# A change to a kernel

A Trainium2 kernel in Tile. Each change is traced through the code before it is run; then its result is given, and at the end why.

## The kernel

This version passes the check below. Parts that the changes do not touch are left out, as marked.

~~~python
import math
from contextlib import ExitStack
import concourse.bass as bass
import concourse.tile as tile
from concourse import mybir
from concourse._compat import with_exitstack
from concourse.masks import make_identity
F32 = mybir.dt.float32
BF16 = mybir.dt.bfloat16
I32 = mybir.dt.int32
AF = mybir.ActivationFunctionType
ALU = mybir.AluOpType
AX = mybir.AxisListType
PSUM = bass.MemoryType.PSUM
DRAM = bass.MemoryType.DRAM
P = 128
GN = 4
GE = 4
AHEAD = 3
TE = 18
UE = 6
EPS = 1e-5
SLOPE = 0.2
TOP_K = 2
CAPACITY_FACTOR = 1.25
@with_exitstack
def gnn_ffn_kernel(ctx: ExitStack, tc: tile.TileContext, x, src, dst, W, att_src, att_dst, bias,
                   g_gamma, g_beta, Wr, br, W1, b1, W2, b2, f_gamma, f_beta, out):
    nc = tc.nc
    N, D = x.shape
    E = src.shape[0]
    H, C = att_src.shape
    HC = H * C
    NX, _, F = W1.shape
    KD = D // P
    KF = F // P
    KH = HC // P
    C1 = C + 1
    MW = H * C1
    TW = MW + H
    NT = -(-N // P)
    NA = (NT + 1) * P
    groups = [list(range(t, min(t + GN, NT))) for t in range(0, NT, GN)]
    def rows(t):
        return min(P, N - t * P)
    ctx.enter_context(tc.manual_schedule())
    keep = ctx.enter_context(tc.tile_pool(name="keep", bufs=1))
    dram = ctx.enter_context(tc.tile_pool(name="dram", bufs=1, space=DRAM))
    table = dram.tile([N, TW], F32, name="table")
    target = dram.tile([N, 2 * H], F32, name="target")
    x1 = dram.tile([N, D], F32, name="x1")
    acc = [dram.tile([NA, MW], F32, name=f"acc{i}") for i in range(2)]
    def node_rows(t2d, ts, w):
        full = [t for t in ts if rows(t) == P]
        got = []
        if full:
            a = t2d[full[0] * P:(full[-1] + 1) * P, 0:w]
            got.append((P, 0, len(full), a.rearrange("(c p) d -> p c d", p=P)))
        if len(full) < len(ts):
            t = ts[-1]
            a = t2d[t * P:t * P + rows(t), 0:w]
            got.append((rows(t), len(full), len(ts), a.rearrange("(c p) d -> p c d", c=1)))
        return got
    def spans(ts):
        full = [t for t in ts if rows(t) == P]
        got = [(P, 0, len(full))] if full else []
        if len(full) < len(ts):
            got.append((rows(ts[-1]), len(full), len(ts)))
        return got
    def across(v, n):
# ... lines 71 to 128 stand in the diff
    nc.gpsimd.iota(i_pj, pattern=[[1, P]], base=0, channel_multiplier=-1)
    i_p = keep.tile([P, 1], I32, name="i_p")
    nc.gpsimd.iota(i_p, pattern=[[1, 1]], base=0, channel_multiplier=1)
    pcol = keep.tile([P, 1], F32, name="pcol")
    nc.vector.tensor_copy(pcol, i_p)
    eps = keep.tile([P, 1], F32, name="eps")
    nc.vector.memset(eps, EPS)
    ones_c = keep.tile([P, 1], F32, name="ones_c")
    nc.vector.memset(ones_c, 1.0)
    ones_r = keep.tile([1, P], F32, name="ones_r")
    nc.vector.memset(ones_r, 1.0)
    def moments(pool, mv, ts, get):
        bn = pool.tile([P, GN, 6], F32, name="bn")
        for j, t in enumerate(ts):
            r = rows(t)
            nc.vector.bn_stats(bn[:r, j, :], get(j, r))
            nc.vector.bn_aggr(mv[:r, j, :], bn[:r, j, :])
    def inverse_std(pool, rstd, mv, ts):
        std = pool.tile([P, GN], F32, name="std")
        for r, c0, c1 in spans(ts):
            nc.scalar.activation(std[:r, c0:c1], mv[:r, c0:c1, 1], AF.Sqrt, bias=eps[:r])
            nc.vector.reciprocal(rstd[:r, c0:c1], std[:r, c0:c1])
# ... lines 151 to 229 stand in the diff
        a = [pool.tile([P, GN, MW], F32, name=f"a{i}") for i in range(2)]
        for a_s, a_d in zip(a, sources):
            if a_d is not None:
                for r, c0, c1, a_r in node_rows(a_d, ts, MW):
                    nc.sync.dma_start(a_s[:r, c0:c1, :], a_r)
        xc = pool.tile([P, GN, D + 1], F32, name="xc")
        for r, c0, c1, a_r in node_rows(x, ts, D):
            nc.sync.dma_start(xc[:r, c0:c1, :D], a_r)
        return a[0], a[1], xc
    def nodes(pool, pm, a0, xc, ts):
        t0 = ts[0]
        den = pool.tile([P, GN, H], F32, name="den")
        for r, c0, c1 in spans(ts):
            av = a0[:r, c0:c1, :].rearrange("p t (h c) -> p t h c", h=H)
            nc.vector.tensor_scalar(den[:r, c0:c1, :], av[:, :, :, C], 1e-16, None, op0=ALU.add)
            nc.vector.reciprocal(den[:r, c0:c1, :], den[:r, c0:c1, :])
        yield
        o = pool.tile([P, GN, D], F32, name="o")
        ob = pool.tile([P, GN, D], F32, name="ob")
        for r, c0, c1 in spans(ts):
            n = c1 - c0
            av = a0[:r, c0:c1, :].rearrange("p t (h c) -> p t h c", h=H)
            nc.vector.tensor_tensor(
                o[:r, c0:c1, :].rearrange("p t (h c) -> p t h c", h=H), av[:, :, :, :C],
                den[:r, c0:c1, :, None].to_broadcast([r, n, H, C]), ALU.mult)
            nc.vector.tensor_add(ob[:r, c0:c1, :], o[:r, c0:c1, :],
                                 vec["bias"][:r, None, :].to_broadcast([r, n, D]))
        yield
        mv = pool.tile([P, GN, 2], F32, name="mvc")
        moments(pool, mv, ts, lambda j, r: ob[:r, j, :])
        yield
        rstd = pool.tile([P, GN], F32, name="rstdc")
        off = pool.tile([P, GN], F32, name="offc")
        inverse_std(pool, rstd, mv, ts)
        for r, c0, c1 in spans(ts):
            nc.vector.scalar_tensor_tensor(off[:r, c0:c1], mv[:r, c0:c1, 0], -1.0,
                                           rstd[:r, c0:c1], op0=ALU.mult, op1=ALU.mult)
        for j, t in enumerate(ts):
            r = rows(t)
            nc.scalar.activation(o[:r, j, :], ob[:r, j, :], AF.Identity, bias=off[:r, j:j + 1],
                                 scale=rstd[:r, j:j + 1])
        yield
        for r, c0, c1 in spans(ts):
            n = c1 - c0
            nc.vector.tensor_mul(ob[:r, c0:c1, :], o[:r, c0:c1, :],
                                 vec["gg"][:r, None, :].to_broadcast([r, n, D]))
            nc.vector.tensor_add(o[:r, c0:c1, :], ob[:r, c0:c1, :],
                                 vec["gb"][:r, None, :].to_broadcast([r, n, D]))
        yield
        mv2 = pool.tile([P, GN, 2], F32, name="mv2")
        for r, c0, c1 in spans(ts):
            nc.vector.scalar_tensor_tensor(
                xc[:r, c0:c1, :D], o[:r, c0:c1, :], 0.0, xc[:r, c0:c1, :D],
                op0=ALU.max, op1=ALU.add)
        moments(pool, mv2, ts, lambda j, r: xc[:r, j, :D])
        yield
        rstd2 = pool.tile([P, GN], F32, name="rstd2")
        inverse_std(pool, rstd2, mv2, ts)
        for r, c0, c1 in spans(ts):
            nc.vector.tensor_copy(stat[:r, t0 + c0:t0 + c1, 0], mv2[:r, c0:c1, 0])
            nc.vector.tensor_copy(stat[:r, t0 + c0:t0 + c1, 1], rstd2[:r, c0:c1])
            nc.vector.tensor_copy(xc[:r, c0:c1, D], mv2[:r, c0:c1, 0])
        for j, t in enumerate(ts):
            r = rows(t)
            nc.tensor.matmul(pm, stat[:r, t, 1:2], xc[:r, j, :], start=(t == 0),
                             stop=(t == NT - 1))
        for r, c0, c1, a in node_rows(x1, ts, D):
            nc.sync.dma_start(a, xc[:r, c0:c1, :D])
    def token_mean(pool, pm):
        sm = pool.tile([1, D + 1], F32, name="sm")
        nc.vector.tensor_copy(sm, pm)
        nc.vector.tensor_scalar(mean, sm[:, :D], sm[:, D:], 1.0 / N, op0=ALU.subtract,
                                op1=ALU.mult)
    CT = TE * P
# ... lines 304 to 364 stand in the diff
            nc.gpsimd.indirect_dma_start(
# ... lines 366 to 382 stand in the diff
        units = [(t, k0) for t in range(NT) for k0 in range(0, TE, UE)]
        with tc.tile_pool(name="pw", bufs=2) as pw, \
                tc.tile_pool(name="pwg", bufs=AH + 2) as pwg, \
                tc.tile_pool(name="pcw", bufs=2) as pcw, \
                tc.tile_pool(name="psb", bufs=1, space=PSUM) as psb, \
                tc.tile_pool(name="psa2", bufs=2, space=PSUM) as psa2, \
                tc.tile_pool(name="psw", bufs=2, space=PSUM) as psw, \
                tc.tile_pool(name="psc", bufs=1, space=PSUM) as psc:
            pm = psc.tile([1, D + 1], F32, name="pm")
            got, ohT, oh, ad, ms, po, group = {}, {}, {}, {}, {}, {}, {}
            def gather(u):
                t, k0 = u
                got[u] = pwg.tile([P, UE, TW], F32, name="rows_w")
                for k in range(UE):
                    nc.gpsimd.indirect_dma_start(
                        out=got[u][:, k, :], out_offset=None, in_=table,
                        in_offset=bass.IndirectOffsetOnAxis(ap=src_c[:, k0 + k, t:t + 1], axis=0))
            def across_rows(u):
                t, k0 = u
                pb_ = psb.tile([P, UE * P], F32, name="pb_")
                for o in range(0, UE * P, 512):
                    n = min(512, UE * P - o)
                    nc.tensor.matmul(pb_[:, o:o + n], ident_b[:, t:t + 1].to_broadcast([P, P]),
                                     wrow_b[:, k0 * P + o:k0 * P + o + n], start=True, stop=True)
                ohT[u] = pw.tile([P, UE * P], BF16, name="ohT", bufs=3)
                nc.vector.tensor_scalar(ohT[u], pb_, pcol, None, op0=ALU.is_equal)
            def targets(u):
                t, k0 = u
                ad[u] = psa2.tile([P, UW + UE * H], F32, name="ad")
                for k in range(UE):
                    nc.tensor.matmul(ad[u][:, k * (6 * H + 1):(k + 1) * (6 * H + 1)],
                                     ohT[u][:, k * P:(k + 1) * P], t3_all[:, t, :],
                                     start=True, stop=True)
                del ohT[u]
            def weights(u):
                rs = got[u]
                av = ad[u][:, :UW].rearrange("p (k v) -> p k v", k=UE)
                adv = pw.tile([P, UE, 2 * H], F32, name="adv")
                nc.vector.tensor_reduce(
                    adv, av[:, :, :6 * H].rearrange("p k (s v) -> p k v s", s=3), AX.X, ALU.add)
                z = pw.tile([P, UE, H], F32, name="zw")
                nc.vector.tensor_add(z, rs[:, :, MW:], adv[:, :, :H])
                z2 = pw.tile([P, UE, H], F32, name="z2w")
                nc.vector.scalar_tensor_tensor(z2, z, SLOPE, z, op0=ALU.mult, op1=ALU.max)
                z3 = pw.tile([P, UE, H], F32, name="z3w")
                nc.vector.tensor_sub(z3, z2, adv[:, :, H:])
                nc.scalar.activation(
                    ad[u][:, UW:].rearrange("p (k h) -> p k h", h=H), z3, AF.Exp)
            def edge_rows(u):
                av = ad[u][:, :UW].rearrange("p (k v) -> p k v", k=UE)
                oh[u] = pw.tile([P, UE, P], F32, name="oh", bufs=3)
                nc.vector.tensor_tensor(oh[u], jrow[:, None, :].to_broadcast([P, UE, P]),
                                        av[:, :, 6 * H:].to_broadcast([P, UE, P]), ALU.is_equal)
            def messages(u):
                ms[u] = pw.tile([P, UE, MW], F32, name="ms", bufs=3)
                pe = ad.pop(u)[:, UW:].rearrange("p (k h) -> p k h", h=H)
                nc.vector.tensor_tensor(
                    ms[u].rearrange("p t (h c) -> p t h c", h=H),
                    got.pop(u)[:, :, :MW].rearrange("p t (h c) -> p t h c", h=H),
                    pe[:, :, :, None].to_broadcast([P, UE, H, C1]), ALU.mult)
            def sums(u):
                t, k0 = u
                if k0 == 0:
                    po[t] = psw.tile([P, MW], F32, name="po_w")
                m, e = ms.pop(u), oh.pop(u)
# ... lines 448 to 452 left out
                g, j, r = t // GN, t % GN, rows(t)
                a0, a1, _ = group[g]
                nc.vector.tensor_add(a0[:r, j, :], po.pop(t)[:r], a1[:r, j, :])
# ... lines 456 to 462 left out
            for n in range(U + 1):
                if n + AH < U:
                    gather(units[n + AH])
                if n < U:
                    t, k0 = units[n]
                    if k0 == 0 and t % GN == 0:
                        group[t // GN] = node_tiles(pcw, groups[t // GN], None, table)
# ... lines 470 to 477 left out
                if n:
                    t, k0 = units[n - 1]
                    sums(units[n - 1])
                    if k0 + UE >= TE and t == groups[t // GN][-1]:
                        a0, _, xc = group.pop(t // GN)
                        running.append(nodes(pcw, pm, a0, xc, groups[t // GN]))
                running = [g for g in running if next(g, running) is None]
            while running:
                running = [g for g in running if next(g, running) is None]
            token_mean(pcw, pm)
    def by_scatter():
        with tc.tile_pool(name="pb1", bufs=1) as pb1, tc.tile_pool(name="pbg", bufs=AHEAD + 2) as pbg, \
                tc.tile_pool(name="pb", bufs=2) as pb, \
                tc.tile_pool(name="pss", bufs=2, space=PSUM) as pss, \
                tc.tile_pool(name="pso", bufs=4, space=PSUM) as pso:
            for ts in groups:
                for r, c0, c1, a in node_rows(target, ts, 2 * H):
                    nc.scalar.dma_start(a, tg_all[:r, ts[0] + c0:ts[0] + c1, :])
            per = NA // P
            zero = pb1.tile([P, 9 * MW], F32, name="zero")
            nc.gpsimd.memset(zero, 0.0)
            acc1 = acc[1].rearrange("(p k) d -> p (k d)", p=P)
            for k in range(0, per, 9):
                n = min(9, per - k) * MW
                nc.scalar.dma_start(acc1[:, k * MW:k * MW + n], zero[:, :n])
            nc.scalar.dma_start(acc[0][N:N + P, :], zero[:, :MW])
            for ts in groups:
                tc0 = pb.tile([P, GN, MW], F32, name="tc0")
                for (r, c0, c1, a), (_, _, _, a_o) in zip(node_rows(table, ts, MW),
                                                          node_rows(acc[0], ts, MW)):
                    nc.scalar.dma_start(tc0[:r, c0:c1, :], a)
                    nc.scalar.dma_start(a_o, tc0[:r, c0:c1, :])
            before = pb1.tile([P, P], F32, name="before")
            nc.vector.tensor_scalar(before, i_pj, 0.0, None, op0=ALU.is_lt)
            spare = pb1.tile([P, 1], F32, name="spare")
            nc.vector.tensor_scalar(spare, pcol, float(N), None, op0=ALU.add)
            TM = E // P
            ET = E - TM * P
            TA = TM + (1 if ET else 0)
            src_i = pb1.tile([P, TA], I32, name="src_g")
            dst_i = pb1.tile([P, TA], I32, name="dst_g")
            for t_i, e in ((src_i, src), (dst_i, dst)):
                if TM:
                    nc.scalar.dma_start(t_i[:, :TM], e[0:TM * P].rearrange("(p t) -> p t", p=P))
                if ET:
                    nc.scalar.dma_start(t_i[:ET, TM:TA], e[TM * P:E].rearrange("(p t) -> p t", t=1))
            dst_f = pb1.tile([P, TA], F32, name="dst_f")
            to_spare = pb1.tile([P, TA], F32, name="to_spare")
            for r, c0, c1 in ((P, 0, TM), (ET, TM, TA)):
                if r and c1 > c0:
                    nc.vector.tensor_copy(dst_f[:r, c0:c1], dst_i[:r, c0:c1])
                    nc.vector.tensor_scalar(to_spare[:r, c0:c1], dst_f[:r, c0:c1], -1.0, spare[:r],
                                            op0=ALU.mult, op1=ALU.add)
            egroups = [(P, list(range(t, min(t + GE, TM)))) for t in range(0, TM, GE)]
# ... lines 532 to 534 left out
            def gather(g, k):
# ... lines 536 to 538 left out
                if k == 0:
                    got[g] = (pbg.tile([P, GE, TW], F32, name="rows_s"),
                              pbg.tile([P, GE, 2 * H], F32, name="rows_t"))
                for to, table_, idx in ((got[g][0], table, src_i), (got[g][1], target, dst_i)):
                    nc.gpsimd.indirect_dma_start(
                        out=to[:r, k, :], out_offset=None, in_=table_,
                        in_offset=bass.IndirectOffsetOnAxis(ap=idx[:r, ts[k]:ts[k] + 1], axis=0))
            eq, where = {}, {}
            def equal_targets(g):
                r, ts = egroups[g]
                n, t0 = len(ts), ts[0]
                ps = pss.tile([P, GE, P], F32, name="ps")
                for k, t in enumerate(ts):
                    nc.tensor.transpose(ps[:, k, :r], dst_f[:r, t:t + 1].to_broadcast([r, P]),
                                        ident[:r, :r])
                eq[g] = pb.tile([P, GE, P], F32, name="eq", bufs=3)
                nc.vector.tensor_tensor(eq[g][:r, :n, :r], ps[:r, :n, :r],
                                        dst_f[:r, t0:t0 + n, None].to_broadcast([r, n, r]),
                                        ALU.is_equal)
                eb = pb.tile([P, GE, P], F32, name="eb")
                nc.vector.tensor_tensor(eb[:r, :n, :r], eq[g][:r, :n, :r],
                                        before[:r, None, :r].to_broadcast([r, n, r]), ALU.mult)
                cnt = pb.tile([P, GE], F32, name="cnt")
                nc.vector.tensor_reduce(cnt[:r, :n], eb[:r, :n, :r], AX.X, ALU.add)
                off = pb.tile([P, GE], F32, name="off")
                nc.vector.scalar_tensor_tensor(off[:r, :n], cnt[:r, :n], 0.0,
                                               to_spare[:r, t0:t0 + n], op0=ALU.is_gt, op1=ALU.mult)
                where[g] = pb.tile([P, GE], I32, name="where", bufs=3)
                nc.vector.tensor_tensor(where[g][:r, :n], off[:r, :n], dst_f[:r, t0:t0 + n], ALU.add)
            sums = {}
            def messages(g):
                r, ts = egroups[g]
                n = len(ts)
                rs, rt = got.pop(g)
                z = pb.tile([P, GE, H], F32, name="ze")
                nc.vector.tensor_add(z[:r, :n], rs[:r, :n, MW:], rt[:r, :n, :H])
                z2 = pb.tile([P, GE, H], F32, name="z2")
                nc.vector.scalar_tensor_tensor(z2[:r, :n], z[:r, :n], SLOPE, z[:r, :n],
                                               op0=ALU.mult, op1=ALU.max)
# ... lines 578 to 581 left out
                ms = pb.tile([P, GE, MW], F32, name="ms")
                nc.vector.tensor_tensor(
                    ms[:r, :n].rearrange("p t (h c) -> p t h c", h=H),
                    rs[:r, :n, :MW].rearrange("p t (h c) -> p t h c", h=H),
                    pe[:r, :n, :, None].to_broadcast([r, n, H, C1]), ALU.mult)
                sums[g] = pb.tile([P, GE, MW], F32, name="sums", bufs=3)
                e = eq.pop(g)
                for k in range(n):
                    po = pso.tile([P, MW], F32, name="po")
                    nc.tensor.matmul(po[:r], e[:r, k, :r], ms[:r, k, :], start=True, stop=True)
                    nc.scalar.copy(sums[g][:r, k, :], po[:r])
            def scatter(g, k):
# ... lines 594 to 596 left out
                nc.gpsimd.indirect_dma_start(
                    out=acc[ts[k] % 2],
                    out_offset=bass.IndirectOffsetOnAxis(ap=where[g][:r, k:k + 1], axis=0),
                    in_=sums[g][:r, k, :], in_offset=None, compute_op=ALU.add)
# ... lines 601 to 604 left out
            for g in range(len(egroups)):
# ... lines 606 to 612 left out
                del sums[g], where[g]
        with tc.tile_pool(name="pgc", bufs=2) as pgc, \
                tc.tile_pool(name="psg", bufs=1, space=PSUM) as psc:
            pm = psc.tile([1, D + 1], F32, name="pm")
            for ts in groups:
                a0, a1, xc = node_tiles(pgc, ts, *acc)
                for r, c0, c1 in spans(ts):
                    nc.vector.tensor_add(a0[:r, c0:c1, :], a0[:r, c0:c1, :], a1[:r, c0:c1, :])
                for _ in nodes(pgc, pm, a0, xc, ts):
                    pass
            token_mean(pgc, pm)
    ordered = nc.values_load(in_order, min_val=0, max_val=1)
# ... lines 625 to 628 left out
    first.close()
    w1s = keep.tile([P, TOP_K, KD, F], F32, name="w1s")
# ... lines 631 to 633 left out
    with tc.tile_pool(name="pr", bufs=1) as pr, tc.tile_pool(name="psr", bufs=1, space=PSUM) as psr:
        def row(name, *shape):
            return pr.tile([1, *shape], F32, name=name)
        p_mean = psr.tile([P, KD], F32, name="p_mean")
        for d in range(KD):
            nc.tensor.matmul(p_mean[:, d:d + 1], mean[:, d * P:(d + 1) * P], ones_r[:, 0:1],
                             start=True, stop=True)
        mean_c = pr.tile([P, KD], F32, name="mean_c")
        nc.vector.tensor_copy(mean_c, p_mean)
        p_lg = psr.tile([1, NX], F32, name="p_lg")
        for d in range(KD):
            nc.tensor.matmul(p_lg, mean_c[:, d:d + 1], Wr_sb[:, d, :],
                             start=(d == 0), stop=(d == KD - 1))
        lg = row("lg", NX)
        nc.vector.tensor_add(lg, p_lg, br_sb)
        def softmax(v, name):
            mx, sh, ex, sm, rc, res = (row(f"{name}{i}", n) for i, n in enumerate((1, NX, NX, 1, 1, NX)))
            nc.vector.tensor_reduce(mx, v, AX.X, ALU.max)
            nc.vector.tensor_scalar(sh, v, mx, None, op0=ALU.subtract)
            nc.scalar.activation(ex, sh, AF.Exp)
            nc.vector.tensor_reduce(sm, ex, AX.X, ALU.add)
            nc.vector.reciprocal(rc, sm)
            nc.vector.tensor_scalar(res, ex, rc, None, op0=ALU.mult)
            return res
        rw = softmax(lg, "sa")
        capacity = float(math.ceil(N * CAPACITY_FACTOR / NX))
        load = row("load", NX)
        nc.vector.tensor_scalar(load, rw, float(N), 1e-30, op0=ALU.mult, op1=ALU.max)
        il = row("il", NX)
        nc.vector.reciprocal(il, load)
        sc = row("sc", NX)
        nc.vector.tensor_scalar(sc, il, capacity, 1.0, op0=ALU.mult, op1=ALU.min)
        rs = row("rs", NX)
        nc.vector.tensor_mul(rs, rw, sc)
        v = softmax(rs, "sb")
        i_ej = pr.tile([1, NX, NX], I32, name="i_ej")
        nc.gpsimd.iota(i_ej, pattern=[[-1, NX], [1, NX]], base=0, channel_multiplier=0)
        earlier = row("earlier", NX, NX)
        nc.vector.tensor_scalar(earlier, i_ej, 0.0, None, op0=ALU.is_lt)
        i_e = pr.tile([1, NX], I32, name="i_e")
        nc.gpsimd.iota(i_e, pattern=[[1, NX]], base=0, channel_multiplier=0)
        number = row("number", NX)
        nc.vector.tensor_copy(number, i_e)
        vj = v[:, None, :].to_broadcast([1, NX, NX])
        ve = v[:, :, None].to_broadcast([1, NX, NX])
        gt, same, tied, ahead = (row(n, NX, NX) for n in ("gt", "same", "tied", "ahead"))
        nc.vector.tensor_tensor(gt, vj, ve, ALU.is_gt)
        nc.vector.tensor_tensor(same, vj, ve, ALU.is_equal)
        nc.vector.tensor_mul(tied, same, earlier)
        nc.vector.tensor_add(ahead, gt, tied)
        rank = row("rank", NX)
        nc.vector.tensor_reduce(rank, ahead, AX.X, ALU.add)
        oh = row("oh", TOP_K + 1, NX)
        prod = row("prod", 2 * TOP_K, NX)
        for k in range(TOP_K):
            nc.vector.tensor_scalar(oh[:, k, :], rank, float(k), None, op0=ALU.is_equal)
            nc.vector.tensor_mul(prod[:, k, :], oh[:, k, :], number)
            nc.vector.tensor_mul(prod[:, TOP_K + k, :], oh[:, k, :], v)
        ew = row("ew", 2 * TOP_K)
        nc.vector.tensor_reduce(ew, prod, AX.X, ALU.add)
        df, ed, dn = row("df", 1), row("ed", 1), row("dn", 1)
        nc.vector.tensor_sub(df, ew[:, 3:4], ew[:, 2:3])
        nc.scalar.activation(ed, df, AF.Exp)
        nc.vector.tensor_scalar(dn, ed, 1.0, None, op0=ALU.add)
        nc.vector.reciprocal(ew[:, 2:3], dn)
        nc.vector.tensor_mul(ew[:, 3:4], ed, ew[:, 2:3])
        wd = row("wd", NX)
        nc.vector.tensor_scalar(wd, oh[:, 0, :], ew[:, 2:3], None, op0=ALU.mult)
        nc.vector.scalar_tensor_tensor(oh[:, 2, :], oh[:, 1, :], ew[:, 3:4], wd,
                                       op0=ALU.mult, op1=ALU.add)
# ... lines 704 to 707 left out
        for w_s, w_d, kn in ((w1s, W1, KD), (w2s, W2, KF)):
            flat = w_d.rearrange("e r c -> (e r) c")
            for k in range(TOP_K):
                at = pr.tile([P, 1], F32, name="at", bufs=2)
                nc.vector.scalar_tensor_tensor(at, ewc[:, k:k + 1], float(kn * P), pcol,
                                               op0=ALU.mult, op1=ALU.add)
                for c in range(kn):
                    ix = pr.tile([P, 1], I32, name="ix", bufs=4)
                    nc.vector.tensor_scalar(ix, at, float(c * P), None, op0=ALU.add)
                    nc.gpsimd.indirect_dma_start(
                        out=w_s[:, k, c, :], out_offset=None, in_=flat,
                        in_offset=bass.IndirectOffsetOnAxis(ap=ix, axis=0))
        for k in range(TOP_K):
            nc.vector.tensor_scalar(w2s[:, k], w2s[:, k], ewc[:, TOP_K + k:TOP_K + k + 1], None,
                                    op0=ALU.mult)
# ... lines 723 to 728 left out
        for c in range(KF):
            nc.tensor.matmul(p_b1[:, c, :], b1_sb[:, c * P:(c + 1) * P], ohc[:, :TOP_K],
# ... lines 731 to 733 left out
        nc.vector.tensor_copy(wdc, ohc[:, TOP_K:].to_broadcast([NX, P]))
        p_b2 = psr.tile([P, D], F32, name="p_b2")
        nc.tensor.matmul(p_b2, wdc, b2_sb, start=True, stop=True)
        nc.vector.tensor_copy(b2w, p_b2)
    with tc.tile_pool(name="pd", bufs=2) as pd, \
            tc.tile_pool(name="pst", bufs=2, space=PSUM) as pst, \
            tc.tile_pool(name="psh", bufs=3, space=PSUM) as psh, \
            tc.tile_pool(name="psy", bufs=2, space=PSUM) as psy:
        ready = {}
        def tokens(i):
            ts = groups[i]
            if i + 2 < len(groups):
                xg[i + 2] = load_rows(pd, "xd", x1, groups[i + 2], 4)
            xd = xg[i]
            xf = pd.tile([P, GN, D], F32, name="xf")
            for j, t in enumerate(ts):
                r = rows(t)
                nc.vector.tensor_scalar(xf[:r, j, :], xd[:r, j, :], stat[:r, t, 0:1],
                                        stat[:r, t, 1:2], op0=ALU.subtract, op1=ALU.mult)
            xT = pd.tile([P, KD, GN * P], F32, name="xfT")
            for d in range(KD):
                pT = pst.tile([P, GN * P], F32, name="pTd")
                n = 0
                for j, t in enumerate(ts):
                    r = rows(t)
                    nc.tensor.transpose(pT[:, n:n + r], xf[:r, j, d * P:(d + 1) * P], ident[:r, :r])
                    n += r
                nc.vector.tensor_copy(xT[:, d, :n], pT[:, :n])
            xb = pd.tile([P, GN, D], F32, name="xb")
            for r, c0, c1 in spans(ts):
# ... lines 764 to 766 left out
        xg = {i: load_rows(pd, "xd", x1, ts, 4) for i, ts in enumerate(groups[:2])}
        tokens(0)
        for i, ts in enumerate(groups):
            xd = xg.pop(i)
            xT, xb, n = ready.pop(i)
            hT = pd.tile([P, TOP_K * KF, GN * P], F32, name="hT")
            for k in range(TOP_K):
                for c in range(KF):
                    ph = psh.tile([P, GN * P], F32, name="phd")
# ... lines 776 to 785 left out
                py = psy.tile([P, D], F32, name="py")
# ... lines 787 to 790 left out
            mv = pd.tile([P, GN, 2], F32, name="mvd")
            rstd = pd.tile([P, GN], F32, name="rstdd")
# ... lines 793 to 829 left out
~~~

## The check

Each version is built for the chip and then run in the instruction-level simulator with its race detector on. The run must end, and the outputs must be finite and agree with the reference within bounds. A version can fail by a data race, a semaphore race, a deadlock, NaN or inf, wrong values, a read of memory that it has not written, or a refusal by the build. The simulator fills memory that was never written with NaN and refuses most reads of bytes that still belong to an earlier tile. Tile gives a tile its slot at its first write; tiles of one tag take their slots in the order in which the code first writes them, while other ready work may be reordered; a deadlock over slots is found when the kernel is built.

## Change 1, to the kernel above

~~~diff
--- before.py
+++ after.py
@@ -71,58 +71,60 @@
         return bass.AP(tensor=v.tensor, offset=v.offset, ap=[[0, P], [1, n]])
     first = ExitStack()
     once = first.enter_context(tc.tile_pool(name="once", bufs=1))
-    W_sb = once.tile([P, KD, HC], F32, name="W_sb")
-    nc.sync.dma_start(W_sb, W.rearrange("(k p) f -> p k f", p=P))
+    early = ExitStack()
+    pa1 = early.enter_context(tc.tile_pool(name="pa1", bufs=1))
+    W_sb = pa1.tile([P, KD, HC], F32, name="W_sb")
+    nc.scalar.dma_start(W_sb, W.rearrange("(k p) f -> p k f", p=P))
+    att_c = pa1.tile([P, 2, KH], F32, name="att_c")
+    for s, att in enumerate((att_src, att_dst)):
+        with nc.allow_non_contiguous_dma(reason="one value of each row"):
+            nc.scalar.dma_start(att_c[:, s, :], bass.AP(tensor=att.tensor, offset=att.offset,
+                                                        ap=[[1, P], [P, KH]]))
     def load_rows(pool, name, of, ts, bufs):
         got = pool.tile([P, GN, D], F32, name=name, bufs=bufs)
         for r, c0, c1, a in node_rows(of, ts, D):
             nc.sync.dma_start(got[:r, c0:c1, :], a)
         return got
-    attbd = once.tile([P, KH, 2 * H], F32, name="attbd")
-    nc.vector.memset(attbd, 0.0)
-    for s, att in enumerate((att_src, att_dst)):
-        for h in range(H):
-            k, r = divmod(h * C, P)
-            nc.scalar.dma_start(attbd[r:r + C, k, s * H + h:s * H + h + 1],
-                                att[h, :].rearrange("(c o) -> c o", o=1))
+    pa = early.enter_context(tc.tile_pool(name="pa", bufs=3))
+    xg = {i: load_rows(pa, "xa", x, ts, 5) for i, ts in enumerate(groups[:4])}
     CE = -(-E // P)
     CE += -CE % 16
     NC_ = -(-E // CE)
     last_n = E - (NC_ - 1) * CE
     FAR = 2 * N + 2 * P
-    drow_i = once.tile([P, CE], I32, name="drow_i")
+    drow_i = pa1.tile([P, CE], I32, name="drow_i")
     nc.gpsimd.memset(drow_i, FAR)
     at = 0
     while at < NC_ - 1:
         n = NC_ - 1 - at
         n = n - n % 16 if n > 16 else n
-        nc.scalar.dma_start(drow_i[at:at + n, :],
-                            dst[at * CE:(at + n) * CE].rearrange("(p t) -> p t", p=n))
+        nc.sync.dma_start(drow_i[at:at + n, :],
+                          dst[at * CE:(at + n) * CE].rearrange("(p t) -> p t", p=n))
         at += n
-    nc.scalar.dma_start(drow_i[at:at + 1, :last_n],
-                        dst[at * CE:E].rearrange("(p t) -> p t", p=1))
-    ends_i = once.tile([P, 4], I32, name="ends_i")
+    nc.sync.dma_start(drow_i[at:at + 1, :last_n],
+                      dst[at * CE:E].rearrange("(p t) -> p t", p=1))
+    ends_i = pa1.tile([P, 4], I32, name="ends_i")
     nc.gpsimd.memset(ends_i, FAR)
     nc.gpsimd.memset(ends_i[:, 1:2], 0)
     with nc.allow_non_contiguous_dma(reason="one target of each row"):
         for col, at, row0, n in ((0, 0, 0, NC_), (1, CE - 1, 0, NC_ - 1), (1, E - 1, NC_ - 1, 1),
                                  (2, CE, 0, NC_ - 1), (3, CE - 1, 0, NC_ - 1)):
             if n:
-                nc.scalar.dma_start(ends_i[row0:row0 + n, col:col + 1],
-                                    bass.AP(tensor=dst.tensor, offset=dst.offset + at,
-                                            ap=[[CE, n], [1, 1]]))
+                nc.sync.dma_start(ends_i[row0:row0 + n, col:col + 1],
+                                  bass.AP(tensor=dst.tensor, offset=dst.offset + at,
+                                          ap=[[CE, n], [1, 1]]))
     vec = {}
     for name, v in (("bias", bias), ("gg", g_gamma), ("gb", g_beta), ("fg", f_gamma), ("fb", f_beta)):
         vec[name] = keep.tile([P, D], F32, name=f"v_{name}")
-        nc.scalar.dma_start(vec[name], across(v, D))
+        nc.sync.dma_start(vec[name], across(v, D))
     Wr_sb = keep.tile([P, KD, NX], F32, name="Wr_sb")
-    nc.scalar.dma_start(Wr_sb, Wr.rearrange("(k p) e -> p k e", p=P))
+    nc.sync.dma_start(Wr_sb, Wr.rearrange("(k p) e -> p k e", p=P))
     br_sb = keep.tile([1, NX], F32, name="br_sb")
-    nc.scalar.dma_start(br_sb, br.rearrange("(o e) -> o e", o=1))
+    nc.sync.dma_start(br_sb, br.rearrange("(o e) -> o e", o=1))
     b1_sb = keep.tile([NX, F], F32, name="b1_sb")
-    nc.scalar.dma_start(b1_sb, b1)
+    nc.sync.dma_start(b1_sb, b1)
     b2_sb = keep.tile([NX, D], F32, name="b2_sb")
-    nc.scalar.dma_start(b2_sb, b2)
+    nc.sync.dma_start(b2_sb, b2)
     ident = keep.tile([P, P], F32, name="ident")
     make_identity(nc, ident)
     i_pj = once.tile([P, P], I32, name="i_pj")
@@ -151,79 +153,145 @@
     def norm_stats(pool, mv, rstd, ts, get):
         moments(pool, mv, ts, get)
         inverse_std(pool, rstd, mv, ts)
+    ad_all = pa1.tile([P, NT, 2 * H], F32, name="ad_all")
+    nc.gpsimd.memset(ad_all[:, NT - 1, :], 0.0)
     tg_all = once.tile([P, NT, 2 * H], F32, name="tg_all")
     t3_all = once.tile([P, NT, 6 * H + 1], BF16, name="t3_all")
-    nc.gpsimd.memset(t3_all, 0.0)
     prow = once.tile([P, 1], F32, name="prow")
     nc.vector.tensor_scalar(prow, pcol, 1.0, None, op0=ALU.add)
-    nc.vector.tensor_copy(t3_all[:, :, 6 * H], prow.to_broadcast([P, NT]))
-    with tc.tile_pool(name="pa", bufs=3) as pa, tc.tile_pool(name="pa1", bufs=1) as pa1, \
-            tc.tile_pool(name="psa", bufs=2, space=PSUM) as psa:
-        WT = pa1.tile([P, KH, D], F32, name="WT")
+    nc.gpsimd.tensor_copy(t3_all[:, :, 6 * H], prow.to_broadcast([P, NT]))
+    psa = early.enter_context(tc.tile_pool(name="psa", bufs=2, space=PSUM))
+    attbd = pa1.tile([P, KH, 2 * H], F32, name="attbd")
+    nc.vector.memset(attbd, 0.0)
+    for h in range(H):
+        k, r = divmod(h * C, P)
+        nc.vector.tensor_copy(attbd[r:r + C, k, h:2 * H:H], att_c[r:r + C, :, k])
+    WT = pa1.tile([P, KH, D], F32, name="WT")
+    for k in range(KH):
+        pw = psa.tile([P, 2, D], F32, name="pT")
+        for d in range(KD):
+            nc.tensor.transpose(pw[:, 0, d * P:(d + 1) * P], W_sb[:, d, k * P:(k + 1) * P], ident)
+        nc.vector.tensor_copy(WT[:, k, :], pw[:, 0, :])
+    WE = pa1.tile([P, KD, HC + 2 * H], F32, name="WE")
+    nc.vector.tensor_copy(WE[:, :, :HC], W_sb)
+    for d in range(KD):
+        pw = psa.tile([P, 2, D], F32, name="pT")
         for k in range(KH):
-            pw = psa.tile([P, D], F32, name="pT")
+            nc.tensor.matmul(pw[:, 0, :2 * H], WT[:, k, d * P:(d + 1) * P], attbd[:, k, :],
+                             start=(k == 0), stop=(k == KH - 1))
+        nc.vector.tensor_copy(WE[:, d, HC:], pw[:, 0, :2 * H])
+    pairs = [list(range(t, min(t + 2, NT))) for t in range(0, NT, 2)]
+    PG = GN // 2
+    tbs, xns, xTs, stats = {}, {}, {}, {}
+    def row_stats(q):
+        if q >= len(pairs):
+            return
+        g, ts = q // PG, groups[q // PG]
+        if q % PG == 0:
+            if g not in xg:
+                xg[g] = load_rows(pa, "xa", x, ts, 5)
+            stats[g] = (pa.tile([P, GN, 2], F32, name="mv"), pa.tile([P, GN], F32, name="rstd"),
+                        pa.tile([P, GN, 6], F32, name="bn"))
+        mv, rstd, bn = stats[g]
+        for t in pairs[q]:
+            r, j = rows(t), t % GN
+            nc.vector.bn_stats(bn[:r, j, :], xg[g][:r, j, :])
+            nc.vector.bn_aggr(mv[:r, j, :], bn[:r, j, :])
+        if pairs[q][-1] == ts[-1]:
+            inverse_std(pa, rstd, mv, ts)
+    def normed(q):
+        if q >= len(pairs):
+            return
+        g = q // PG
+        mv, rstd, _ = stats[g]
+        xns[q] = pa.tile([P, 2, D], F32, name="xn")
+        for i, t in enumerate(pairs[q]):
+            r, j = rows(t), t % GN
+            nc.vector.tensor_scalar(xns[q][:r, i, :], xg[g][:r, j, :], mv[:r, j, 0:1],
+                                    rstd[:r, j:j + 1], op0=ALU.subtract, op1=ALU.mult)
+        if pairs[q][-1] == groups[g][-1]:
+            del stats[g], xg[g]
+            if g + 4 < len(groups):
+                xg[g + 4] = load_rows(pa, "xa", x, groups[g + 4], 5)
+    def transposed(q):
+        if q >= len(pairs):
+            return
+        pT = psa.tile([P, 2, D], F32, name="pT")
+        xn = xns.pop(q)
+        for i, t in enumerate(pairs[q]):
+            r = rows(t)
             for d in range(KD):
-                nc.tensor.transpose(pw[:, d * P:(d + 1) * P], W_sb[:, d, k * P:(k + 1) * P], ident)
-            nc.vector.tensor_copy(WT[:, k, :], pw)
-        WE = pa1.tile([P, KD, HC + 2 * H], F32, name="WE")
-        nc.vector.tensor_copy(WE[:, :, :HC], W_sb)
-        for d in range(KD):
-            pw = psa.tile([P, 2 * H], F32, name="pw")
-            for k in range(KH):
-                nc.tensor.matmul(pw, WT[:, k, d * P:(d + 1) * P], attbd[:, k, :],
-                                 start=(k == 0), stop=(k == KH - 1))
-            nc.vector.tensor_copy(WE[:, d, HC:], pw)
-        xg = {i: load_rows(pa, "xa", x, ts, 4) for i, ts in enumerate(groups[:3])}
-        for i, ts in enumerate(groups):
-            if i + 3 < len(groups):
-                xg[i + 3] = load_rows(pa, "xa", x, groups[i + 3], 4)
-            xa = xg.pop(i)
-            mv = pa.tile([P, GN, 2], F32, name="mv")
-            rstd = pa.tile([P, GN], F32, name="rstd")
-            norm_stats(pa, mv, rstd, ts, lambda j, r: xa[:r, j, :])
-            tb = pa.tile([P, GN, TW], F32, name="tb")
-            ad = pa.tile([P, GN, 2 * H], F32, name="ad")
-            tg = tg_all[:, ts[0]:ts[-1] + 1, :]
-            t3 = t3_all[:, ts[0]:ts[-1] + 1, :6 * H]
-            z = pa.tile([P, GN, H], F32, name="z")
-            for j, t in enumerate(ts):
-                r = rows(t)
-                xn = pa.tile([P, D], F32, name="xn")
-                nc.vector.tensor_scalar(xn[:r], xa[:r, j, :], mv[:r, j, 0:1], rstd[:r, j:j + 1],
-                                        op0=ALU.subtract, op1=ALU.mult)
-                pT = psa.tile([P, D], F32, name="pT")
-                for d in range(KD):
-                    nc.tensor.transpose(pT[:, d * P:d * P + r], xn[:r, d * P:(d + 1) * P],
-                                        ident[:r, :r])
-                xT = pa.tile([P, KD, P], F32, name="xT")
-                nc.scalar.copy(xT[:, :, :r], pT.rearrange("p (d q) -> p d q", d=KD)[:, :, :r])
-                ph = psa.tile([P, HC + 2 * H], F32, name="ph")
-                for d in range(KD):
-                    nc.tensor.matmul(ph[:r], xT[:, d, :r], WE[:, d, :],
-                                     start=(d == 0), stop=(d == KD - 1))
-                nc.scalar.copy(
-                    tb[:r, j, :MW].rearrange("p (h c) -> p h c", h=H)[:, :, :C],
-                    ph[:r, :HC].rearrange("p (h c) -> p h c", h=H))
-                nc.vector.tensor_copy(ad[:r, j, :], ph[:r, HC:])
+                nc.tensor.transpose(pT[:, i, d * P:d * P + r], xn[:r, i, d * P:(d + 1) * P],
+                                    ident[:r, :r])
+        xTs[q] = pa.tile([P, 2, KD, P], F32, name="xT")
+        pv = pT.rearrange("p i (d q) -> p i d q", d=KD)
+        for r, c0, c1 in spans(pairs[q]):
+            nc.scalar.copy(xTs[q][:, c0:c1, :, :r], pv[:, c0:c1, :, :r])
+    def products(q):
+        g, ts = q // PG, groups[q // PG]
+        if q % PG == 0:
+            tbs[g] = pa.tile([P, GN, TW], F32, name="tb")
+        tb = tbs[g]
+        ph = psa.tile([P, 2, 512], F32, name="ph")
+        xT = xTs.pop(q)
+        for i, t in enumerate(pairs[q]):
+            r = rows(t)
+            for d in range(KD):
+                nc.tensor.matmul(ph[:r, i, :HC + 2 * H], xT[:, i, d, :r], WE[:, d, :],
+                                 start=(d == 0), stop=(d == KD - 1))
+        t0 = pairs[q][0]
+        j0 = t0 % GN
+        for r, c0, c1 in spans(pairs[q]):
+            nc.scalar.copy(
+                tb[:r, j0 + c0:j0 + c1, :MW].rearrange("p t (h c) -> p t h c", h=H)[:, :, :, :C],
+                ph[:r, c0:c1, :HC].rearrange("p t (h c) -> p t h c", h=H))
+            nc.scalar.copy(ad_all[:r, t0 + c0:t0 + c1, :], ph[:r, c0:c1, HC:HC + 2 * H])
+        if pairs[q][-1] == ts[-1]:
             for r, c0, c1 in spans(ts):
-                g = (slice(None, r), slice(c0, c1))
                 nc.gpsimd.memset(
                     tb[:r, c0:c1, :MW].rearrange("p t (h c) -> p t h c", h=H)[:, :, :, C], 1.0)
-                nc.vector.tensor_copy(tb[g + (slice(MW, TW),)], ad[g + (slice(0, H),)])
-                nc.vector.tensor_copy(tg[g + (slice(0, H),)], ad[g + (slice(H, 2 * H),)])
-                nc.vector.tensor_add(z[g], ad[g + (slice(0, H),)], ad[g + (slice(H, 2 * H),)])
-                nc.vector.scalar_tensor_tensor(tg[g + (slice(H, 2 * H),)], z[g], SLOPE, z[g],
-                                               op0=ALU.mult, op1=ALU.max)
-                left = tg
-                for i in range(3):
-                    part = slice(2 * H * i, 2 * H * (i + 1))
-                    nc.vector.tensor_copy(t3[g + (part,)], left[g])
-                    if i < 2:
-                        rest = pa.tile([P, GN, 2 * H], F32, name=f"rest{i}")
-                        nc.vector.tensor_sub(rest[g], left[g], t3[g + (part,)])
-                        left = rest
+                nc.gpsimd.tensor_copy(tb[:r, c0:c1, MW:],
+                                      ad_all[:r, ts[0] + c0:ts[0] + c1, :H])
             for r, c0, c1, a in node_rows(table, ts, TW):
                 nc.sync.dma_start(a, tb[:r, c0:c1, :])
+            del tbs[g]
+    def target_values(t0, t1):
+        n = t1 - t0
+        tg = tg_all[:, t0:t1, :]
+        z = pa.tile([P, n, H], F32, name="z", bufs=1)
+        nc.vector.tensor_copy(tg[:, :, :H], ad_all[:, t0:t1, H:])
+        nc.vector.tensor_add(z, ad_all[:, t0:t1, :H], ad_all[:, t0:t1, H:])
+        nc.vector.scalar_tensor_tensor(tg[:, :, H:], z, SLOPE, z, op0=ALU.mult, op1=ALU.max)
+        left = tg
+        for i in range(3):
+            part = t3_all[:, t0:t1, 2 * H * i:2 * H * (i + 1)]
+            nc.vector.tensor_copy(part, left)
+            if i < 2:
+                rest = pa.tile([P, n, 2 * H], F32, name=f"rest{i}", bufs=1)
+                nc.vector.tensor_sub(rest, left, part)
+                left = rest
+    def tables(others):
+        steps = len(pairs)
+        row_stats(0)
+        row_stats(1)
+        normed(0)
+        row_stats(2)
+        normed(1)
+        transposed(0)
+        done = 0
+        for q in range(steps):
+            row_stats(q + 3)
+            normed(q + 2)
+            transposed(q + 1)
+            products(q)
+            next(others, None)
+            at = pairs[q][0]
+            if at - done >= NT // 3 and steps - q > 4:
+                target_values(done, at)
+                done = at
+        for _ in others:
+            pass
+        target_values(done, NT)
     stat = keep.tile([P, NT, 2], F32, name="stat")
     mean = keep.tile([1, D], F32, name="mean")
     def node_tiles(pool, ts, *sources):
@@ -304,61 +372,54 @@
     src_c = once.tile([P, TE, NT], I32, name="src_c")
     wrow_b = once.tile([P, CT], BF16, name="wrow_b")
     ident_b = once.tile([P, P], BF16, name="ident_b")
-    nc.vector.tensor_copy(ident_b, ident)
     jrow = once.tile([P, P], F32, name="jrow")
     in_order = once.tile([1, 1], I32, name="in_order")
-    with tc.tile_pool(name="pq", bufs=1) as pq, tc.tile_pool(name="psq", bufs=1, space=PSUM) as psq:
+    pq = early.enter_context(tc.tile_pool(name="pq", bufs=1))
+    psq = early.enter_context(tc.tile_pool(name="psq", bufs=1, space=PSUM))
+    def stretches():
+        p_few = psq.tile([P, NT + 8], F32, name="p_few")
+        nc.vector.tensor_copy(ident_b, ident)
         nc.vector.tensor_scalar(jrow, i_pj, prow, None, op0=ALU.add)
+        yield
         first_of = pq.tile([P, NT], I32, name="first_of")
         nc.gpsimd.iota(first_of, pattern=[[P, NT]], base=0, channel_multiplier=0)
         first_f = pq.tile([P, NT], F32, name="first_f")
         nc.vector.tensor_copy(first_f, first_of)
+        yield
         tcol = pq.tile([P, 1], F32, name="tcol")
         nc.vector.tensor_scalar(tcol, pcol, float(P), None, op0=ALU.mult)
+        yield
         drow = pq.tile([P, CE], F32, name="drow")
         nc.vector.tensor_copy(drow, drow_i)
+        yield
         ends = pq.tile([P, 4], F32, name="ends")
         nc.vector.tensor_copy(ends, ends_i)
         under = pq.tile([P, NT], F32, name="under")
         nc.vector.tensor_scalar(under, first_f, ends[:, 0:1], None, op0=ALU.is_lt)
+        yield
         bound = pq.tile([P, 1], F32, name="bound")
         nc.vector.tensor_reduce(bound, under, AX.X, ALU.add)
         nc.vector.tensor_scalar(bound, bound, float(P), None, op0=ALU.mult)
+        yield
         less = pq.tile([P, CE], F32, name="less")
         nc.vector.tensor_scalar(less, drow, bound, None, op0=ALU.is_lt)
+        yield
         n_less = pq.tile([P, 1], F32, name="n_less")
         nc.vector.tensor_reduce(n_less, less, AX.X, ALU.add)
+        yield
         here = pq.tile([P, NT], F32, name="here")
         nc.vector.tensor_scalar(here, first_f, bound, n_less, op0=ALU.is_equal, op1=ALU.mult)
+        yield
         past = pq.tile([P, NT], F32, name="past")
         nc.vector.tensor_scalar(past, first_f, ends[:, 3:4], None, op0=ALU.is_gt)
         nc.vector.scalar_tensor_tensor(here, past, float(CE), here, op0=ALU.mult, op1=ALU.max)
-        p_start = psq.tile([1, NT], F32, name="p_start")
+        yield
+        p_start, p_startc, p_bad = p_few[:1, :NT], p_few[:, NT:NT + 1], p_few[:1, NT + 1:NT + 4]
         nc.tensor.matmul(p_start, ones_c, here, start=True, stop=True)
-        p_startc = psq.tile([P, 1], F32, name="p_startc")
         nc.tensor.matmul(p_startc[:NT], here, ones_c, start=True, stop=True)
+        yield
         start_i = pq.tile([P, 1], I32, name="start_i")
         nc.vector.tensor_scalar(start_i[:NT], p_startc[:NT], float(E - CT), None, op0=ALU.min)
-        bad = pq.tile([P, 3], F32, name="bad")
-        reach = pq.tile([P, 1], F32, name="reach")
-        nc.vector.tensor_sub(reach, ends[:, 1:2], bound)
-        nc.vector.tensor_scalar(bad[:, 0:1], reach, float(P), None, op0=ALU.is_ge)
-        nc.vector.tensor_tensor(bad[:, 1:2], ends[:, 2:3], ends[:, 1:2], ALU.is_lt)
-        down = pq.tile([P, CE], F32, name="down")
-        nc.vector.tensor_tensor(down[:, 1:], drow[:, 1:], drow[:, :CE - 1], ALU.is_lt)
-        nc.vector.tensor_reduce(bad[:, 2:3], down[:, 1:], AX.X, ALU.add)
-        starts = pq.tile([1, NT + 1], F32, name="starts")
-        nc.vector.memset(starts, float(E))
-        nc.vector.tensor_copy(starts[:, :NT], p_start)
-        many = pq.tile([1, NT + 3], F32, name="many")
-        nc.vector.tensor_sub(many[:, :NT], starts[:, 1:], starts[:, :NT])
-        nc.vector.tensor_scalar(many[:, :NT], many[:, :NT], float(CT), None, op0=ALU.is_gt)
-        p_bad = psq.tile([1, 3], F32, name="p_bad")
-        nc.tensor.matmul(p_bad, ones_c, bad, start=True, stop=True)
-        nc.vector.tensor_copy(many[:, NT:], p_bad)
-        n_bad = pq.tile([1, 1], F32, name="n_bad")
-        nc.vector.tensor_reduce(n_bad, many, AX.X, ALU.add)
-        nc.vector.tensor_scalar(in_order, n_bad, 0.0, None, op0=ALU.is_equal)
         drow2 = pq.tile([P, CT], I32, name="drow2")
         srow2 = pq.tile([P, CT], I32, name="srow2")
         for t_i, e in ((drow2, dst), (srow2, src)):
@@ -366,17 +427,51 @@
                 out=t_i[:NT, :], out_offset=None,
                 in_=bass.AP(tensor=e.tensor, offset=e.offset, ap=[[1, E], [1, 1]]),
                 in_offset=bass.IndirectOffsetOnAxis(ap=start_i[:NT, :], axis=0))
+        yield
+        bad = pq.tile([P, 3], F32, name="bad")
+        reach = pq.tile([P, 1], F32, name="reach")
+        nc.vector.tensor_sub(reach, ends[:, 1:2], bound)
+        nc.vector.tensor_scalar(bad[:, 0:1], reach, float(P), None, op0=ALU.is_ge)
+        yield
+        nc.vector.tensor_tensor(bad[:, 1:2], ends[:, 2:3], ends[:, 1:2], ALU.is_lt)
+        yield
+        down = pq.tile([P, CE], F32, name="down")
+        nc.vector.tensor_tensor(down[:, 1:], drow[:, 1:], drow[:, :CE - 1], ALU.is_lt)
+        yield
+        nc.vector.tensor_reduce(bad[:, 2:3], down[:, 1:], AX.X, ALU.add)
+        yield
+        starts = pq.tile([1, NT + 1], F32, name="starts")
+        nc.vector.memset(starts, float(E))
+        nc.vector.tensor_copy(starts[:, :NT], p_start)
+        yield
+        many = pq.tile([1, NT + 3], F32, name="many")
+        nc.vector.tensor_sub(many[:, :NT], starts[:, 1:], starts[:, :NT])
+        nc.vector.tensor_scalar(many[:, :NT], many[:, :NT], float(CT), None, op0=ALU.is_gt)
+        yield
+        nc.tensor.matmul(p_bad, ones_c, bad, start=True, stop=True)
+        yield
+        nc.vector.tensor_copy(many[:, NT:], p_bad)
+        yield
+        n_bad = pq.tile([1, 1], F32, name="n_bad")
+        nc.vector.tensor_reduce(n_bad, many, AX.X, ALU.add)
+        nc.vector.tensor_scalar(in_order, n_bad, 0.0, None, op0=ALU.is_equal)
+        yield
         nc.gpsimd.memset(wrow_b, 0.0)
+        yield
         nc.vector.tensor_scalar(wrow_b[:NT], drow2[:NT], tcol[:NT], None, op0=ALU.subtract)
         srow = pq.tile([P, CT], F32, name="srow")
-        nc.scalar.copy(srow[:NT], srow2[:NT])
+        nc.gpsimd.tensor_copy(srow[:NT], srow2[:NT])
+        yield
         for k0 in range(0, TE, 4):
             n = min(4, TE - k0)
-            p_t = psq.tile([P, 4, P], F32, name="p_t", bufs=2)
+            p_t = psq.tile([P, 4, P], F32, name="p_t")
             for k in range(n):
                 nc.tensor.transpose(p_t[:, k, :NT], srow[:NT, (k0 + k) * P:(k0 + k + 1) * P],
                                     ident[:NT, :NT])
+            yield
             nc.vector.tensor_copy(src_c[:, k0:k0 + n, :], p_t[:, :n, :NT])
+    tables(stretches())
+    early.close()
     def by_tiles():
         AH = 4
         UW = UE * (6 * H + 1)
~~~

### Trace

1. The diff, in order.
- Hunk 1: `W_sb` moves to a new pool `pa1` under `early`. `att_c` [P,2,KH] replaces the per-head DMAs into `attbd`. Pool `pa` opens early and `xa` loads start with 4 groups in 5 slots. `drow_i` and `ends_i` move to `pa1`, and several loads move from scalar to sync.
- Hunk 2: new `ad_all`; the memset of `t3_all` goes; `prow` is copied by gpsimd; `attbd` is built by vector copies. The table loop becomes the pipeline `row_stats`/`normed`/`transposed`/`products`, working on pairs, with PSUM tags `pT` [P,2,D] and `ph` [P,2,512]. `target_values` covers ranges of tiles.
- Hunk 3: the order check becomes the generator `stretches`; `p_start`, `p_startc` and `p_bad` share `p_few`.
- Hunk 4: the rest of `stretches` with yields, where `p_t` drops to one buffer and `srow` moves to gpsimd, then `tables(stretches())` and `early.close()`.

2. Does `att_c` hold the right values? Its source pattern is `[[1, P], [P, KH]]`, so element [p,k] is flat att[k*P+p]. The head h value c lies at flat h*C+c, which is k, r = divmod(h*C, P), partition r+c. The slice `h:2 * H:H` gives columns h and h+H, two items, against `att_c[r:r + C, :, k]` of shape [C,2]. Columns H: are the destination part, as before. All of `att_c` is written, since HC = KH*P.

3. Is the vector copy legal at start partition r? DMA took any start; a compute engine works from quadrant starts. With C = 32, 64 or 128, r is a multiple of 32. C is not printed, so a C of 16 cannot be excluded. `divmod(h * C, P)` already supposes that a head does not straddle a chunk. This remains a small residual risk.

4. Removed memset of `t3_all`: who writes the rows past r of the last tile? `nc.gpsimd.memset(ad_all[:, NT - 1, :], 0.0)` fills all 128 partitions of the last tile, and then `products` overwrites `[:r]`. Every other tile is full. `target_values` takes all partitions: `tg`, `z`, each `part` and `rest` are written whole for tiles t0 to t1. Column 6H comes from the gpsimd copy of `prow`, whose values 1 to 128 are exact in bf16. Every byte that `targets` reads is therefore written.

5. Ranges of `target_values`. After `products(q)`, `at = pairs[q][0]`, so tiles below `at` are already in `ad_all`. `steps - q > 4` needs at least five pairs, so NT >= 9 and NT//3 >= 3, and the range is never empty. The final call runs from `done` to NT. `z` and `rest` have one slot, and each one's users run on the vector queue in program order.

6. Pipeline trips. Does `normed` ever precede the `rstd` of its group? Group 0 is pairs 0 and 1. `inverse_std` runs in `row_stats(1)`, before `normed(0)`. At q=0: `row_stats(3)` completes group 1, then `normed(2)`. In a middle trip, q=4: `row_stats(7)` ends group 3, then `normed(6)`. An even pair always follows the next pair's statistics, and a last group of one pair ends itself. At the end, the functions return when q >= len(pairs), while `products(steps-1)` uses the xT made one trip earlier.

7. Slots. `xa` has five: four live, and group g+4 is requested at the end of group g, taking the slot free at first and afterwards that of group g-1, whose readers have been issued earlier. Stats tags hold at most two live groups of three slots, xn two pairs of three, xT two of three. `tb` is finished by gpsimd and the table DMA before its third successor. Is there a cycle between sync and the others? The table DMA waits for ACT and gpsimd writes that depend on loads ahead of it on sync. For its slot, a later `xa` load waits for an older group's readers on the vector queue, of which `normed` is the last. No cycle forms.

8. PSUM space. HC = D follows from `o` being viewed with h and c, and `pm` [1,D+1] fits one bank, so D < 512. With D of 128 or 256, `pT` is at most 2*256*4 = 2048 bytes, one bank, two slots: 2. `ph` is 4096 bytes, two banks, two slots: 4. `p_few` is 1 and `p_t` [P,4,P] is 1. The total is 8, exactly the limit. D = 384 would overflow, but nothing printed indicates it.

9. Accumulation. In `ph`, index i=0 and i=1 begin in separate banks, and each d loop is contiguous on PE. In `pT`, transposes pack one bank and accumulate nothing. In `p_few`, `p_start`, `p_startc` and later `p_bad` are single matmuls on disjoint columns. The Trainium skill's PSUM page says that the first matmul's flag clears bits and not data, so `p_start` and `p_startc` stay readable. The vector reads are of the same tile as the PE writes, so bank dependencies serialize them.

10. ACT reads `ph[:r, c0:c1, :HC]` across two banks. The skill's page on advanced details allows one instruction to read several PSUM banks. The view p t h c has three free dimensions. The rows and columns read are those the matmuls wrote: full span, then partial span separately. `pv[:, c0:c1, :, :r]` reads just the r columns transposed.

11. GpSimd operands: `tb`, `ad_all`, `t3_all`, `prow`, `srow`, `srow2` are all SBUF. The copy of `ad_all` into `tb` follows ACT's write through a tracked dependency, which also covers the warning that Pool order is not a barrier between cores.

12. The single `p_t`: transposes are issued, a yield, then the vector copy, then the next tile. The next first write comes after the copy in code, so the slot frees. `start_i` is set before the indirect gathers, and `wrow_b` is cleared before its `[:NT]` write. The loop `for _ in others` drains what is left before `early.close()`, so `in_order`, `src_c` and `wrow_b` are complete. The tables used later, `tg_all`, `t3_all`, `jrow` and `ident_b`, live in `once`.

13. SBUF: `pq` and `pa` now coexist. `drow2`, `srow2` and `srow` take 27,648 bytes; with D = 256, `xa` takes 20 KiB and `tb` about 13 KiB. With the rest this stays well below 208 KiB for plausible E.

14. Weighing: no certain fault was met. The riskiest new access is the whole-partition read of `ad_all` in the last tile, closed by the memset of `ad_all[:, NT - 1, :]`. The residual risks are the exact eight banks and the start partition in step 3. The forecast is that the version passes.

Verdict before the run: it passes the check (chance of passing: 84 in 100).

### Result

The version passed the check. It also gave the right result on a Trainium2 chip.

## Why change 1 passed

A near version read memory that it had not written, or went out of bounds:

~~~text
RuntimeError: Attempt to read data for sbuf tensor t3_all_140 (id: 32) accessed memory that's partially uninitialized
~~~

From that version to this one:

~~~diff
--- before.py
+++ after.py
@@ -160,4 +160,5 @@
     prow = once.tile([P, 1], F32, name="prow")
     nc.vector.tensor_scalar(prow, pcol, 1.0, None, op0=ALU.add)
+    nc.gpsimd.tensor_copy(t3_all[:, :, 6 * H], prow.to_broadcast([P, NT]))
     psa = early.enter_context(tc.tile_pool(name="psa", bufs=2, space=PSUM))
     attbd = pa1.tile([P, KH, 2 * H], F32, name="attbd")
~~~

The change deletes `nc.gpsimd.memset(t3_all, 0.0)`, which had given every byte of `t3_all` a value. After that, each column needs its own writer. Columns 0 to 6H-1 come from the three `part` copies in `target_values`, over all 128 partitions and, through the last call `target_values(done, NT)`, over all tiles. Column 6H has one writer only: `nc.gpsimd.tensor_copy(t3_all[:, :, 6 * H], prow.to_broadcast([P, NT]))`. `targets` then reads all 6H+1 columns as `t3_all[:, t, :]`.

The near version differs by that one line. Its run stopped with "sbuf tensor t3_all_140 ... partially uninitialized", which fits column 6H being the unwritten part; the message names the tensor, not the reader, which is likely the matmul in `targets`. The rule, that a read like this one of `t3_all` needs every byte written, comes from the check and the message.

The rows past r in the last tile are kept by `nc.gpsimd.memset(ad_all[:, NT - 1, :], 0.0)`; a version without that line was not run.

The trace in hindsight. The forecast was right. Step 4 decided it: it lists the writers of `t3_all` after the memset goes and names the gpsimd copy for column 6H, the line that the near version lacks. Step 14, though, ranks the `ad_all` memset as the riskiest place; the run shows the column as a proven one. Step 6 holds, and more widely than it says: `row_stats(q + 3)` precedes `normed(q + 2)`, so every pair that has a next one, odd ones too, follows the next pair's statistics. Steps 3, 8 and 13 rested on unprinted shapes (C, D, E); the pass settles start partitions, the eight banks and SBUF space for these inputs.

To carry over. When a whole-tile memset is removed, list every column and partition that later reads take and find a writer for each, a constant column beside computed ones included.
